# RWKV block followed by top-2 routed experts and a shared expert

A Trainium2 kernel in raw Bass, and a series of changes to it. Each change is traced through the code, then its result is given.

The first block runs the RWKV part over `CH` chunks of `CT` = 4 row tiles as a software pipeline: each compute engine's `turn(i, at)` handles several chunks at different lags, with a four-turn prologue and a four-turn drain around a loop. Counting semaphores in `s`, one increment per chunk for most stages, order the engines and guard the reuse of the chunk buffers. The `experts` block then routes each row to two experts: the vector engine computes slots and tile owners, the tensor engine supplies cross-partition counts, and the sync queue copies each tile's first-layer weights from `we1_sb` into `w1[m]`. GpSimd gathers rows into fifteen `xg` buffers and scatters results from five `yo` buffers, after a shared expert has run on the dense rows. A last stage weighs the two expert outputs, adds them, normalises and stores.

## The inputs

The reference program's inputs, by name, type and shape:

~~~text
L0_attn_x: float32 [16, 256, 128]
L0_attn_ln0_w: float32 [128]
L0_attn_ln0_b: float32 [128]
L0_attn_ln1_w: float32 [128]
L0_attn_ln1_b: float32 [128]
L0_attn_ln2_w: float32 [128]
L0_attn_ln2_b: float32 [128]
L0_attn_time_decay: float32 [128]
L0_attn_time_first: float32 [128]
L0_attn_tmk: float32 [128]
L0_attn_tmv: float32 [128]
L0_attn_tmr: float32 [128]
L0_attn_Wk: float32 [128, 128]
L0_attn_Wv: float32 [128, 128]
L0_attn_Wr: float32 [128, 128]
L0_attn_Wo: float32 [128, 128]
L0_attn_cmk: float32 [128]
L0_attn_cmr: float32 [128]
L0_attn_Wfk: float32 [512, 128]
L0_attn_Wfr: float32 [128, 128]
L0_attn_Wfv: float32 [128, 512]
L0_ffn_Ws1: float32 [128, 512]
L0_ffn_bs1: float32 [512]
L0_ffn_Ws2: float32 [256, 128]
L0_ffn_bs2: float32 [128]
L0_ffn_We1: float32 [12, 128, 768]
L0_ffn_be1: float32 [12, 768]
L0_ffn_We2: float32 [12, 384, 128]
L0_ffn_be2: float32 [12, 128]
L0_ffn_Wr: float32 [128, 12]
L0_ffn_br: float32 [12]
~~~

## The kernel

This version passes the check below. Parts that the changes do not touch are left out, as marked.

~~~python
import concourse.bass as bass
from concourse import mybir
from contextlib import ExitStack
def build(nc, x, out, vecs, rows, sqw, wfk, wfv, wrt, ws1, ws2, we1, we2, be1, be2, bs2):
    F32, BF16 = mybir.dt.float32, mybir.dt.bfloat16
    I32, U32 = mybir.dt.int32, mybir.dt.uint32
    ALU = mybir.AluOpType
    ACT = mybir.ActivationFunctionType
    AX = mybir.AxisListType
    ds = bass.ds
    B, T, C = x.shape
    P = 128
    N = B * T
    NT = N // P
    CT = 4
    CH = NT // CT
    W = CT * P
    SQ = W // T
    E = we1.shape[0]
    HR = we2.shape[1]
    HK = HR // P
    H1 = 2 * HR
    HF = wfk.shape[1] // P
    HS = ws2.shape[0] // P
    K = 2
    SLOTS = K * N
    TILES = (SLOTS + E * (P - 1)) // P
    U = 5
    UX = 3 * U
    assert TILES % UX == 0
    EPS, NEG, TAU = 1e-5, -1e38, 1.5
    JB = 8
    NJ = K * NT
    NQ = NJ // JB
    x_v = x.rearrange("b t c -> (b t) c").rearrange("(n p) c -> p n c", p=P)
    out_v = out.rearrange("b t c -> (b t) c").rearrange("(n p) c -> p n c", p=P)
    table = nc.dram_tensor("token_table", (N, C), F32, kind="Internal").ap()
    table_v = table.rearrange("(n p) c -> p n c", p=P)
    routed = nc.dram_tensor("routed_rows", (SLOTS + TILES * P, C), F32, kind="Internal").ap()
    routed_v = routed[0:SLOTS, :].rearrange("(k n p) c -> p k n c", p=P, k=K)
    ctx = ExitStack()
    with ctx:
        def sb(name, shape, dt=F32):
            return ctx.enter_context(nc.sbuf_tensor(name, shape, dt))
        def sem(name):
            return ctx.enter_context(nc.semaphore(name))
# ... lines 47 to 62 left out
        NV = vecs.shape[1]
        v_sb = sb("v_sb", [P, NV])
        LN1W, LN1B, LN2W, LN2B, DECAY, FIRST, TMK, TMV, TMR, CMK, CMR, BS1 = range(12)
        NB = (E * C + C) // P
# ... lines 67 to 79 left out
        def col(n):
            return v_sb[:, n:n + 1]
# ... lines 82 to 102 left out
        def tmp(name, shape, dt=F32):
            return block_buffers.enter_context(nc.sbuf_tensor(name, shape, dt))
        bst = {n: tmp(f"bst{n}", [P, CT, 6]) for n in "0123"}
        mv = {n: tmp(f"mv{n}", [P, CT, 2]) for n in "0123"}
        veps = {n: tmp(f"veps{n}", [P, CT]) for n in "0123"}
        negm = {n: tmp(f"negm{n}", [P, CT]) for n in "0123"}
        rstd = {n: tmp(f"rstd{n}", [P, CT]) for n in "0123"}
        nmr = {n: tmp(f"nmr{n}", [P, CT]) for n in "0123"}
        z0 = tmp("z0", [P, CT, C])
        z0w = tmp("z0w", [P, CT, C])
# ... lines 113 to 161 left out
        GROUPS = TILES // U
        BITS = (E - 1).bit_length()
        SPAN = U + 1
        LOW = 4
# ... lines 166 to 183 left out
        def scratch(name, shape, dt=F32):
            return routing_buffers.enter_context(nc.sbuf_tensor(name, shape, dt))
# ... lines 186 to 198 left out
        UA = 3
        actT = [sb(f"actT{m}", [P, HR]) for m in range(UA)]
        yo = [sb(f"yo{m}", [P, C]) for m in range(U)]
        w1 = [sb(f"w1_{m}", [P, H1]) for m in range(U)]
        fin = [gsh[:, m, :].rearrange("p (n c) -> p n c", c=C) for m in range(2)]
        fo = [ash[:, m, :].rearrange("p (n c) -> p n c", c=C) for m in range(2)]
        fst = [sb(f"fst{m}", [P, CT, 6]) for m in range(2)]
        fmv = [sb(f"fmv{m}", [P, CT, 2]) for m in range(2)]
        fve = [sb(f"fve{m}", [P, CT]) for m in range(2)]
        fne = [sb(f"fne{m}", [P, CT]) for m in range(2)]
        frs = [sb(f"frs{m}", [P, CT]) for m in range(2)]
        fnm = [sb(f"fnm{m}", [P, CT]) for m in range(2)]
        banks = [ctx.enter_context(nc.psum_tensor(f"bank{i}", [P, 512], F32)) for i in range(8)]
        pk, pv, pr, pT, pf0, pf1, pkv, po = banks
        pf = (pf0, pf1)
        s = {}
        for n in ("w_loaded mix_w_ready x_loaded consts pool_consts edges scaled "
                  "bn0 bn1 bn2 bn3 pow0 pow1 pow2 pow3 nmr0 nmr1 nmr2 nmr3 "
                  "z0_ready z0w_ready x0_ready z1_ready hT_psum hT_ready k_ready v_ready r_ready "
                  "pp_ready delta_ready gaps_ready exp_ready ev_ready states_ready rec_ready s13_ready y_half nd_ready den_ready th_ready yT_ready "
                  "po_ready x1_ready z2_ready h2_psum h2_ready d2_ready mixed2 fk_ready relu_done split "
                  "sq_pool sq_act r2_ready th2_ready kv_ready x2_step x3_ready xn_ready xnT_psum xnT_ready "
                  "logits_psum logits_ready table_written xnT_kept expert_w_loaded iotas").split():
            s[n] = sem(n)
        first_block = ExitStack()
        block = first_block.enter_context(nc.Block())
        @block.sync
        def _(sp):
            sp.dma_start(x_all[:, 0:CT, :], x_v[:, 0:CT, :]).then_inc(s["x_loaded"], 16)
            sp.dma_start(rows_sb[:, :], rows.partition_broadcast(P)).then_inc(s["w_loaded"], 16)
            sp.dma_start(v_sb[:, :], vecs).then_inc(s["w_loaded"], 16)
            sp.dma_start(sq_sb[:, :, :], sqw.rearrange("s p c -> p s c")).then_inc(s["w_loaded"], 16)
            sp.dma_start(wfk_sb[:, :], wfk).then_inc(s["w_loaded"], 16)
            sp.dma_start(wfv_sb[:, :, :], wfv.rearrange("(j p) c -> p j c", p=P)).then_inc(s["w_loaded"], 16)
            sp.dma_start(wrt_sb[:, :], wrt).then_inc(s["w_loaded"], 16)
            with sp.Fori(1, CH) as c:
                sp.wait_ge(s["x_loaded"], c * 16)
                sp.dma_start(x_all[:, ds(c * CT, CT), :], x_v[:, ds(c * CT, CT), :]).then_inc(s["x_loaded"], 16)
            for to, of in ((be1_sb[:, :], be1),
                           (braw[:, 0:B2], be2.rearrange("e h -> (e h)").rearrange("(p a) -> p a", a=B2)),
                           (braw[:, B2:NB], bs2.rearrange("(p a) -> p a", a=NB - B2)),
                           (ws1_sb[:, :], ws1), (ws2_sb[:, :, :], ws2.rearrange("(j p) c -> p j c", p=P)),
                           (we1_sb[:, :, :], we1.rearrange("e d h -> d e h")),
                           (we2_sb[:, :, :, :], we2.rearrange("e (j p) c -> p e j c", p=P))):
                sp.dma_start(to, of).then_inc(s["expert_w_loaded"], 16)
            with sp.Fori(0, CH) as c:
                sp.wait_ge(s["xn_ready"], c + 1)
                sp.dma_start(table_v[:, ds(c * CT, CT), :], xnc[:, :, :]).then_inc(s["table_written"], 16)
                sp.wait_ge(s["xnT_ready"], c + 1)
                sp.dma_start(xnT_all[:, ds(c * W, W)], xnTc[:, :]).then_inc(s["xnT_kept"], 16)
        DEPTH = 4
        def pipeline(eng, turn):
            def run(i):
                def at(lag, step, *args):
                    if not isinstance(i, int) or 0 <= i - lag < CH:
                        step(i - lag, *args)
                turn(i, at)
            for i in range(DEPTH):
                run(i)
            with eng.Fori(DEPTH, CH) as i:
                run(i)
            for i in range(CH, CH + DEPTH):
                run(i)
        def after(eng, name, count):
            if not (isinstance(count, int) and count <= 0):
                eng.wait_ge(s[name], count)
        @block.vector
        def _(v):
# ... lines 267 to 272 left out
            nv.memset(scan_on[:, :, :], 1.0)
            nv.memset(eps4[:, :], EPS)
            nv.memset(ones_row[:, :], 1.0)
            nv.memset(minus4[:, :], -1.0)
            nv.memset(half[:, :], -0.5).then_inc(s["edges"], 1)
            def prepare():
                v.wait_ge(s["w_loaded"], 6 * 16)
                nv.tensor_scalar(dec[:, 1:2], col(CMR), -1.0, 1.0, ALU.mult, ALU.add)
                nv.tensor_scalar(dec[:, 2:5], v_sb[:, TMK:TMR + 1], -1.0, 1.0, ALU.mult, ALU.add).then_inc(s["scaled"], 1)
                v.wait_ge(s["scaled"], 1)
                for n in range(3):
                    nv.tensor_scalar(mixa[:, n, :], sq_sb[:, n, :], col(TMK + n), None, ALU.mult)
                    last = nv.tensor_scalar(mixb[:, n, :], sq_sb[:, n, :], dec[:, 2 + n:3 + n], None, ALU.mult)
                nv.tensor_scalar(mix2[:, 0, :], sq_sb[:, 4, :], col(CMR), None, ALU.mult)
                last = nv.tensor_scalar(mix2[:, 1, :], sq_sb[:, 4, :], dec[:, 1:2], None, ALU.mult)
                last.then_inc(s["mix_w_ready"], 1)
                v.wait_ge(s["consts"], 1)
                nv.tensor_scalar(dec[:, 0:1], dec[:, 5:6], -1.0, None, ALU.mult).then_inc(s["scaled"], 1)
                v.wait_ge(s["scaled"], 2)
                nv.memset(scan_on[:, :, 0:1], 0.0)
                v.wait_ge(s["iotas"], 1)
                nv.tensor_copy(lane_bf[:, :], lane_i[:, :])
                nv.tensor_copy(lane_f[:, :], lane_i[:, :])
                nv.tensor_copy(part_f[:, :], part_i[:, :])
                nv.tensor_copy(left_bf[:, :], left_i[:, :])
                nv.tensor_copy(thr_f[:, :], thr_i[:, :])
                nv.tensor_copy(keep_first[:, :], keep_i[:, :]).then_inc(s["scaled"], 1)
            def split_biases():
                v.wait_ge(s["expert_w_loaded"], 7 * 16)
                for n, (of, to) in enumerate(((braw, bleft), (bleft, bleft2))):
                    nv.tensor_copy(bpart[n][:, :], of[:, :]).then_inc(s["split"], 1)
                    v.wait_ge(s["split"], 2 * n + 1)
                    nv.tensor_tensor(to[:, :], of[:, :], bpart[n][:, :], ALU.subtract).then_inc(s["split"], 1)
                    v.wait_ge(s["split"], 2 * n + 2)
                nv.tensor_copy(bpart[2][:, :], bleft2[:, :]).then_inc(s["split"], 1)
            def stats(n, tiles, c):
                bn = s["bn" + n]
                for t in range(CT):
                    last = nv.bn_stats(bst[n][:, t, :], tiles[:, t, :])
                last.then_inc(bn, 1)
                v.wait_ge(bn, c * 2 + 1)
                nv.memset(wait_here[:, :], 0.0)
                for t in range(CT):
                    last = nv.bn_aggr(mv[n][:, t, :], bst[n][:, t, :])
                last.then_inc(bn, 1)
            def stats0(c):
                after(v, "nmr0", c)
                v.wait_ge(s["x_loaded"], (c + 1) * 16)
                stats("0", x_all[:, ds(c * CT, CT), :], c)
            def stats1(c):
                after(v, "nmr1", c)
                v.wait_ge(s["x0_ready"], c + 1)
                stats("1", x0_all[:, ds(c * CT, CT), :], c)
            def stats2(c):
                after(v, "nmr2", c)
                v.wait_ge(s["x1_ready"], c + 1)
                stats("2", x1c, c)
            def stats3(c):
                after(v, "nmr3", c)
                v.wait_ge(s["x3_ready"], c + 1)
                stats("3", x3c, c)
            def by_sequence(ap):
                return ap.rearrange("p (q t) -> p q t", t=T)
            def maximum(c):
                after(v, "delta_ready", c)
                v.wait_ge(s["k_ready"], c + 1)
                for q in range(SQ):
                    last = nv.tensor_tensor_scan(pp[:, q, 1:T + 1], dec[:, 0:1].to_broadcast([P, T]),
                                                 pk[:, q * T:(q + 1) * T], NEG, ALU.add, ALU.max)
                last.then_inc(s["pp_ready"], 1)
            def gaps(c):
                after(v, "gaps_ready", c)
                v.wait_ge(s["pp_ready"], c + 1)
                nv.scalar_tensor_tensor(by_sequence(gap[:, 0, :]), pp[:, :, 0:T], dec[:, 0:1], by_sequence(pk[:, :]),
                                        ALU.add, ALU.subtract)
                nv.scalar_tensor_tensor(by_sequence(gap[:, 1, :]), by_sequence(pk[:, :]), col(FIRST), pp[:, :, 0:T],
                                        ALU.add, ALU.subtract).then_inc(s["delta_ready"], 1)
            def weigh_v(c):
                after(v, "states_ready", c)
                after(v, "den_ready", c)
                v.wait_ge(s["exp_ready"], c + 1)
                v.wait_ge(s["v_ready"], c + 1)
                nv.tensor_tensor(e2v[:, :], new_in_state, pv[:, :], ALU.mult)
                nv.tensor_tensor(new_v[:, :], new_in_output, pv[:, :], ALU.mult).then_inc(s["ev_ready"], 1)
            def states(c):
                after(v, "nd_ready", c)
                v.wait_ge(s["ev_ready"], c + 1)
                for q in range(SQ):
                    at = slice(q * T, (q + 1) * T)
                    nv.tensor_tensor_scan(ab[:, 0, q, 1:T + 1], old_in_state[:, at], e2v[:, at], 0.0, ALU.mult, ALU.add)
                    last = nv.tensor_tensor_scan(ab[:, 1, q, 1:T + 1], old_in_state[:, at], new_in_state[:, at], 0.0,
                                                 ALU.mult, ALU.add)
                last.then_inc(s["states_ready"], 1)
# ... lines 366 to 371 left out
            def one_over(c):
                after(v, "yT_ready", c)
                v.wait_ge(s["den_ready"], c + 1)
                nv.reciprocal(rec[:, :], nd[:, 1, :]).then_inc(s["rec_ready"], 1)
# ... lines 376 to 388 left out
            def x3(c):
# ... lines 390 to 394 left out
                v.wait_ge(s["s13_ready"], c + 1)
                after(v, "xn_ready", c)
                nv.scalar_tensor_tensor(x3c[:, :, :].rearrange("p n c -> p (n c)"), x2c[:, :], 0.5,
                                        s13[:, :, :].rearrange("p n c -> p (n c)"),
                                        ALU.mult, ALU.add).then_inc(s["x3_ready"], 1)
            def logits(c):
                v.wait_ge(s["logits_psum"], c + 1)
                nv.tensor_tensor(lg[:, ds(c * CT, CT), :], pT[:, 0:CT * E].rearrange("p (n e) -> p n e", e=E),
                                 br_sb.unsqueeze(1).to_broadcast([P, CT, E]), ALU.add).then_inc(s["logits_ready"], 1)
            def turn(i, at):
                at(0, stats0)
                if isinstance(i, int) and i == 0:
                    prepare()
                if isinstance(i, int) and i == 2:
                    split_biases()
                at(3, stats2)
# ... lines 411 to 424 left out
        def _(a):
# ... lines 426 to 428 left out
            def apply(n, to, of):
                for t in range(CT):
                    last = na.activation(to[:, t, :], of[:, t, :], ACT.Identity,
                                         bias=nmr[n][:, t:t + 1], scale=rstd[n][:, t:t + 1])
                return last
            def norm0(c):
                a.wait_ge(s["nmr0"], c + 1)
                after(a, "z0w_ready", c)
                apply("0", z0, x_all[:, ds(c * CT, CT), :]).then_inc(s["z0_ready"], 1)
            def norm1(c):
                a.wait_ge(s["nmr1"], c + 1)
                after(a, "hT_psum", c)
                apply("1", z1, x0_all[:, ds(c * CT, CT), :]).then_inc(s["z1_ready"], 1)
            def norm2(c):
                a.wait_ge(s["nmr2"], c + 1)
                after(a, "h2_psum", c)
                apply("2", z2, x1c).then_inc(s["z2_ready"], 1)
            def norm3(c):
                a.wait_ge(s["nmr3"], c + 1)
                after(a, "xnT_psum", c)
                after(a, "table_written", c * 16)
                apply("3", xnc, x3c).then_inc(s["xn_ready"], 1)
            def affine1(c):
                a.wait_ge(s["hT_psum"], c + 1)
# ... lines 453 to 461 left out
            def by_channel(c):
                a.wait_ge(s["xnT_psum"], c + 1)
                after(a, "logits_psum", c)
                after(a, "xnT_kept", c * 16)
                na.activation(xnTc[:, :], pT[:, :], ACT.Copy).then_inc(s["xnT_ready"], 1)
            def below(c):
                a.wait_ge(s["delta_ready"], c + 1)
                after(a, "exp_ready", c)
                na.activation(below_p[:, :, :], gap[:, :, :], ACT.Relu, scale=-1.0)
                na.activation(below_m[:, :, :], gap[:, :, :], ACT.Relu).then_inc(s["gaps_ready"], 1)
            def factors(c):
                a.wait_ge(s["gaps_ready"], c + 1)
                after(a, "den_ready", c)
                na.activation(e_plus[:, :, :], below_p[:, :, :], ACT.Exp, scale=-1.0)
                na.activation(e_minus[:, :, :], below_m[:, :, :], ACT.Exp, scale=-1.0).then_inc(s["exp_ready"], 1)
            def x1(c):
                after(a, "s13_ready", c)
# ... lines 479 to 481 left out
            def gate(c):
                a.wait_ge(s["r_ready"], c + 1)
                after(a, "y_half", c)
                na.activation(th[:, :], pr[:, :], ACT.Tanh, scale=0.5).then_inc(s["th_ready"], 1)
            def gate2(c):
                a.wait_ge(s["r2_ready"], c + 1)
                after(a, "x2_step", c)
                na.activation(th2[:, :], pr[:, :], ACT.Tanh, scale=0.5).then_inc(s["th2_ready"], 1)
# ... lines 490 to 494 left out
            def square(c, j):
                a.wait_ge(s["relu_done"], c * HF + j + 1)
                na.activation(kf[:, j, :], kf[:, j, :], ACT.Square).then_inc(s["sq_act"], 1)
# ... lines 498 to 517 left out
        def over_deviation(g, ve, nm, rs, nmr_, mv_, step, c, ready):
# ... lines 519 to 521 left out
            g.wait_ge(step, c * 2 + 1)
            ng.tensor_tensor(rs[:, :], ve[:, :], half[:, :], ALU.pow).then_inc(step, 1)
            g.wait_ge(step, c * 2 + 2)
            ng.tensor_tensor(nmr_[:, :], nm[:, :], rs[:, :], ALU.mult).then_inc(ready, 1)
        @block.gpsimd
        def _(g):
            ng = nc.gpsimd
            ng.memset(ident[:, :], 0.0).then_inc(s["pool_consts"], 1)
            g.wait_ge(s["pool_consts"], 1)
            ng.affine_select(out=ident[:, :], in_=ident[:, :], compare_op=ALU.not_equal, fill=1.0,
                             base=0, pattern=[[-1, P]], channel_multiplier=1).then_inc(s["pool_consts"], 1)
            g.wait_ge(s["edges"], 1)
            ng.affine_select(out=upper[:, :], in_=ones_bf[:, :], compare_op=ALU.is_gt, fill=0.0,
                             base=0, pattern=[[1, P]], channel_multiplier=-1)
            ng.iota(lane_i[:, :], pattern=[[1, P]], base=0, channel_multiplier=0)
            ng.iota(part_i[:, :], pattern=[[1, 1]], base=0, channel_multiplier=1)
            ng.iota(left_i[:, :], pattern=[[-1, NJ]], base=NJ, channel_multiplier=0)
            ng.iota(thr_i[:, :], pattern=[[P, NT]], base=0, channel_multiplier=0)
            ng.iota(keep_i[:, :], pattern=[[-1, E]], base=E, channel_multiplier=0).then_inc(s["iotas"], 1)
            def deviation(c, n):
                g.wait_ge(s["bn" + n], c * 2 + 2)
                after(g, ("z0_ready", "z1_ready", "z2_ready", "xn_ready")[int(n)], c)
                over_deviation(g, veps[n], negm[n], rstd[n], nmr[n], mv[n], s["pow" + n], c, s["nmr" + n])
            def weigh0(c):
                if isinstance(c, int) and c == 0:
                    g.wait_ge(s["w_loaded"], 6 * 16)
                g.wait_ge(s["z0_ready"], c + 1)
                after(g, "x0_ready", c)
                ng.tensor_tensor(z0w[:, :, :], z0[:, :, :], ln0w.unsqueeze(1).to_broadcast([P, CT, C]),
                                 ALU.mult).then_inc(s["z0w_ready"], 1)
            def shift0(c):
                g.wait_ge(s["z0w_ready"], c + 1)
                ng.tensor_tensor(x0_all[:, ds(c * CT, CT), :], z0w[:, :, :],
                                 ln0b.unsqueeze(1).to_broadcast([P, CT, C]), ALU.add).then_inc(s["x0_ready"], 1)
            def change(c):
                g.wait_ge(s["h2_ready"], c + 1)
                after(g, "mixed2", c)
                ng.tensor_tensor(d2[:, :, :], h2T[:, :, 1:T + 1], h2T[:, :, 0:T], ALU.subtract).then_inc(s["d2_ready"], 1)
            def add_new(c):
                g.wait_ge(s["nd_ready"], c + 1)
                ng.tensor_tensor(nd[:, 0, :], nd[:, 0, :], new_v[:, :], ALU.add)
                ng.tensor_tensor(nd[:, 1, :], nd[:, 1, :], new_in_output, ALU.add).then_inc(s["den_ready"], 1)
            def square(c, j):
                g.wait_ge(s["relu_done"], c * HF + j + 1)
                ng.tensor_tensor(kf[:, j, :], kf[:, j, :], kf[:, j, :], ALU.mult).then_inc(s["sq_pool"], 1)
            def residual(c):
                g.wait_ge(s["x1_ready"], c + 1)
                after(g, "x3_ready", c)
                ng.tensor_tensor(s13[:, :, :], x1c[:, :, :], x_all[:, ds(c * CT, CT), :], ALU.add).then_inc(s["s13_ready"], 1)
            def turn(i, at):
                at(0, deviation, "0")
                at(4, deviation, "3")
                at(3, change)
                at(2, add_new)
                at(0, weigh0)
                at(0, shift0)
                at(3, residual)
                at(3, square, 0)
                at(3, square, 2)
                at(0, deviation, "1")
                at(2, deviation, "2")
            pipeline(g, turn)
        @block.tensor
        def _(t):
# ... lines 586 to 590 left out
            def turned(of):
                for n in range(CT):
                    last = nt.transpose(pT[:, n * P:(n + 1) * P], of[:, n, :], ident[:, :])
                return last
            def bank_free(i, *uses):
                for name, chunks in uses[:1] if not isinstance(i, int) else uses:
                    after(t, name, min(chunks, CH) if isinstance(i, int) else chunks)
            def mixed(c, n, to, name):
                o = to[:, :].rearrange("p (q t) -> p q t", t=T)
                nt.matmul(o, mixa[:, n, :], hT[:, :, 1:T + 1], start=True, stop=False)
                nt.matmul(o, mixb[:, n, :], hT[:, :, 0:T], start=False, stop=True).then_inc(s[name], 1)
            def keys(c):
                t.wait_ge(s["hT_ready"], c + 1)
                after(t, "delta_ready", c)
                mixed(c, 0, pk, "k_ready")
            def values(c):
                t.wait_ge(s["hT_ready"], c + 1)
                after(t, "ev_ready", c)
                mixed(c, 1, pv, "v_ready")
            def receptance(c, i):
                t.wait_ge(s["hT_ready"], c + 1)
                bank_free(i, *receptance_bank(i))
                mixed(c, 2, pr, "r_ready")
            def turn1(c, i):
                t.wait_ge(s["z1_ready"], c + 1)
                bank_free(i, *turn1_bank(i))
                turned(z1).then_inc(s["hT_psum"], 1)
            def turn2(c, i):
                t.wait_ge(s["z2_ready"], c + 1)
                bank_free(i, *turn2_bank(i))
                turned(z2).then_inc(s["h2_psum"], 1)
            def turn3(c, i):
                t.wait_ge(s["xn_ready"], c + 1)
                bank_free(i, *turn3_bank(i))
                turned(xnc).then_inc(s["xnT_psum"], 1)
            def router(c, i):
                t.wait_ge(s["xnT_ready"], c + 1)
                bank_free(i, *router_bank(i))
                for n in range(CT):
                    last = nt.matmul(pT[:, n * E:(n + 1) * E], xnTc[:, n * P:(n + 1) * P], wrt_sb[:, :],
                                     start=True, stop=True)
                last.then_inc(s["logits_psum"], 1)
            def hidden(c, j):
                if j == 0:
# ... lines 635 to 664 left out
            def receptance_bank(i):
                return ("th2_ready", i - 1), ("th_ready", i)
            def receptance2_bank(i):
                return ("th_ready", i), ("th2_ready", i - 2)
            def turn1_bank(i):
                return ("logits_ready", i - 3), ("xnT_ready", i - 3), ("h2_ready", i - 2), ("hT_ready", i)
            def turn2_bank(i):
                return ("hT_ready", i + 1), ("logits_ready", i - 3), ("xnT_ready", i - 3), ("h2_ready", i - 2)
            def turn3_bank(i):
                return ("h2_ready", i - 1), ("hT_ready", i + 1), ("logits_ready", i - 3), ("xnT_ready", i - 3)
            def router_bank(i):
                return ("xnT_ready", i - 2), ("h2_ready", i - 1), ("hT_ready", i + 1), ("logits_ready", i - 3)
# ... lines 677 to 693 left out
        for n in ("route prefix_ready totals_ready fall_exp gap_ready rows_zero rows_moved shared_rows_moved xn_loaded "
                  "tiles_step tiles_ready map_used rows_step owner_known owner_spread of_expert_ready bias_psum bias_ready owner_ready "
                  "sh_gate sh_up sh_gelu sh_raw sh_act sh_out sh_taken sh_added "
                  "rows_ready xT_psum xT_ready gate_ready up_ready gelu_ready act_ready y_ready yo_ready "
                  "weights_ready first_weighed first_added fin_sum fin_ready fin_pow fin_nmr fin_out").split():
            s2[n] = sem("e_" + n)
        YB = 4
# ... lines 701 to 705 left out
        LAST = TILES // UX - 1
# ... lines 707 to 713 left out
        def _(sp):
            sp.wait_ge(s["table_written"], CH * 16)
            sp.wait_ge(s["xnT_kept"], CH * 16)
            sp.dma_start(xn_all[:, :, :], table_v).then_inc(s2["xn_loaded"], 16)
            sp.wait_ge(s2["rows_zero"], 1)
            sp.wait_ge(s["split"], 5)
            for lo, hi, base, zeroed, name in ((B2, NB, BS2, 1, "shared_rows_moved"), (0, B2, BE2, 2, "rows_moved")):
                sp.wait_ge(s2["rows_zero"], zeroed)
                for n in range(3):
                    sp.dma_start(bias_rows[n:n + 1, base:base + (hi - lo) * P], bpart[n][:, lo:hi]).then_inc(s2[name], 16)
            sp.wait_ge(s2["owner_ready"], 1)
            for r in range(TILES // U):
                word = sp.value_load(packed[0:1, r:r + 1])
                for m in range(U):
                    n = r * U + m
                    e = sp.snap((word >> (BITS * (m + 1))) & (2 ** BITS - 1)).with_bounds(min_val=0, max_val=E - 1)
                    if n >= U:
                        sp.wait_ge(s2["up_ready"], (n - U + 1) * HK)
                    sp.dma_start(w1[m][:, :], we1_sb[:, ds(e, 1), :].rearrange("p a h -> p (a h)")).then_inc(w1_loaded[m], 16)
            for m in range(U):
                sp.wait_ge(scattered[m], TILES // U * 16)
            def load(c, m):
                sp.dma_start(y_first[:, ds(c * CT, CT), :], routed_v[:, 0, ds(c * CT, CT), :]).then_inc(y_loaded[m], 16)
                sp.dma_start(y_second[:, ds(c * CT, CT), :], routed_v[:, 1, ds(c * CT, CT), :]).then_inc(y_loaded[m], 16)
            for m in range(YB):
                load(m, m)
            with sp.Fori(1, CH // YB) as r:
                for m in range(YB):
                    sp.wait_ge(y_loaded[m], r * 32)
                    load(r * YB + m, m)
            with sp.Fori(0, CH // 2) as r:
                for b in range(2):
                    sp.wait_ge(s2["fin_out"], r * 2 + b + 1)
                    sp.dma_start(out_v[:, ds((r * 2 + b) * CT, CT), :], fo[b][:, :, :]).then_inc(stored[b], 16)
            for b in range(2):
                sp.wait_ge(stored[b], CH // 2 * 16)
# ... lines 750 to 754 left out
        def after2(eng, name, count):
            if not (isinstance(count, int) and count <= 0):
                eng.wait_ge(name if not isinstance(name, str) else s2[name], count)
        def last_stage(eng, step):
            def steps(r):
                for m in range(YB):
                    step(r * YB + m, m, m % 2, r * (YB // 2) + m // 2, r)
# ... lines 762 to 766 left out
        def chunk_ahead(c, m, r):
            return None if isinstance(c, int) and c == CH - 1 else (c + 1, (m + 1) % YB, r + (m + 1) // YB)
        def later(c):
            return not (isinstance(c, int) and c == 0)
        @experts.gpsimd
        def _(g):
            ng = nc.gpsimd
            ng.memset(bias_rows[:, BS2:BS2 + C], 0.0).then_inc(s2["rows_zero"], 1)
            ng.memset(bias_rows[:, 0:BS2], 0.0).then_inc(s2["rows_zero"], 1)
            def gather(n):
                if n < UX:
                    g.wait_ge(s2["rows_ready"], 1)
                else:
                    g.wait_ge(s2["xT_psum"], n - UX + 1)
                ng.indirect_dma_start(xg[n % UX][:, :], None, table,
                                      bass.IndirectOffsetOnAxis(ap=row_in[:, n:n + 1], axis=0)).then_inc(gathered[n % UX], 16)
            def scatter(n):
                g.wait_ge(s2["yo_ready"], n + 1)
                ng.indirect_dma_start(routed, bass.IndirectOffsetOnAxis(ap=row_out[:, n:n + 1], axis=0), yo[n % U][:, :],
                                      None).then_inc(scattered[n % U], 16)
            def shared_act(c):
                for j in range(HS):
                    g.wait_ge(s2["sh_gelu"], c * HS + j + 1)
                    g.wait_ge(s2["sh_raw"], c * HS + j + 1)
                    ng.tensor_tensor(ash[:, j, :], ash[:, j, :], gsh[:, j, :], ALU.mult).then_inc(s2["sh_act"], 1)
            def shared_add(c):
                g.wait_ge(s2["sh_taken"], c + 1)
                ng.tensor_tensor(x_all[:, ds(c * CT, CT), :], x_all[:, ds(c * CT, CT), :],
                                 xn_all[:, ds(c * CT, CT), :], ALU.add).then_inc(s2["sh_added"], 1)
            shared_act(0)
            g.wait_ge(s2["xn_loaded"], 16)
            with g.Fori(1, CH - 2) as c:
                shared_act(c)
                shared_add(c - 1)
            for c in range(CH - 2, CH):
                shared_act(c)
                shared_add(c - 1)
            shared_add(CH - 1)
            for n in range(UX):
                gather(n)
            for n in range(TILES):
                scatter(n)
                if n + UX < TILES:
                    gather(n + UX)
            def deviation(c, b):
                g.wait_ge(s2["fin_ready"], c * 2 + 2)
                after2(g, "fin_out", c - 1)
                over_deviation(g, fve[b], fne[b], frs[b], fnm[b], fmv[b], s2["fin_pow"], c, s2["fin_nmr"])
            def add_first(c):
                at = ds(c * CT, CT)
                g.wait_ge(s2["first_weighed"], c + 1)
                ng.tensor_tensor(x_all[:, at, :], x_all[:, at, :], y_first[:, at, :], ALU.add).then_inc(s2["first_added"], 1)
            def step(c, m, b, uses, r):
                if later(c):
                    deviation(c - 1, 1 - b)
                if chunk_ahead(c, m, r):
                    add_first(c + 1)
            add_first(0)
            last_stage(g, step)
            deviation(CH - 1, 1)
        @experts.vector
        def _(v):
            nv = nc.vector
            done = [0]
            def routed_by(ins):
                done[0] += 1
                ins.then_inc(s2["route"], 1)
                v.wait_ge(s2["route"], done[0])
            def over(ap, n):
                return ap.unsqueeze(2).to_broadcast([P, ap.shape[1], n])
            def under(ap, n):
                return ap.unsqueeze(1).to_broadcast([P, n, ap.shape[1]])
# ... lines 839 to 856 left out
            routed_by(nv.tensor_tensor(start[:, :], cumt[:, :], ntl[:, :], ALU.subtract))
            routed_by(nv.tensor_scalar(start[:, :], start[:, :], float(P), None, ALU.mult))
            routed_by(nv.tensor_tensor(more[:, :, :], incl[:, :, :], tot[:, :, :], ALU.subtract))
            routed_by(nv.tensor_tensor(more[:, :, :], more[:, :, :], over(start[:, :], NT), ALU.add))
# ... lines 861 to 866 left out
            routed_by(nv.tensor_copy(slot_i[:, :], slot[:, :, :].rearrange("p k n -> p (k n)")))
            routed_by(nv.tensor_scalar(tile_s[:, :], slot_i[:, :], P.bit_length() - 1, None, ALU.arith_shift_right))
            routed_by(nv.tensor_scalar(lane_s[:, :], slot_i[:, :], P - 1, None, ALU.bitwise_and))
            routed_by(nv.tensor_copy(tile_j[:, :], tile_s[:, :]))
            routed_by(nv.tensor_copy(lane_j[:, :], lane_s[:, :]))
            routed_by(nv.tensor_tensor(before[:, :, :], cumt[0:1, :].unsqueeze(1).to_broadcast([1, TILES, E]),
                                       lane_f[0:1, 0:TILES].unsqueeze(2).to_broadcast([1, TILES, E]), ALU.is_le))
            routed_by(nv.tensor_reduce(owner_f[:, :], before[:, :, :], AX.X, ALU.add))
            nv.tensor_scalar(owner_f[:, :], owner_f[:, :], float(E - 1), None, ALU.min).then_inc(s2["owner_known"], 1)
            v.wait_ge(s2["owner_known"], 1)
            nv.memset(owner[:, :], 0.0)
# ... lines 878 to 884 left out
            for n, (lo, hi) in enumerate(((0, LOW), (LOW, SPAN))):
                routed_by(nv.tensor_reduce(part_of[n][:, :], owner_at[:, :, lo:hi], AX.X, ALU.add))
                routed_by(nv.tensor_copy(part_int[n][:, :], part_of[n][:, :]))
            routed_by(nv.tensor_scalar(part_int[1][:, :], part_int[1][:, :], LOW * BITS, None, ALU.logical_shift_left))
            nv.tensor_tensor(packed[:, :], part_int[0][:, :], part_int[1][:, :], ALU.bitwise_or).then_inc(s2["owner_ready"], 1)
            v.wait_ge(s2["owner_spread"], 1)
            routed_by(nv.tensor_scalar(pad_f[:, :], lane_f[:, 0:TILES], float(P), part_f[:, 0:1], ALU.mult, ALU.add))
            nv.tensor_scalar(of_expert[:, :], ps_tot[0:E, 0:TILES], part_f[0:E, 0:1], None,
                             ALU.is_equal).then_inc(s2["of_expert_ready"], 1)
            def map_batch(q, b):
# ... lines 895 to 900 left out
                v.wait_ge(s2["tiles_step"], q + 1)
                nv.tensor_scalar(tile_val[b][:, :, 0, :], oh_tile[b][:, :, :], part_f[:, 0:1], None, ALU.mult)
                nv.tensor_tensor(tile_val[b][:, :, 1, :], oh_tile[b][:, :, :],
                                 left_bf[:, ds(q * JB, JB)].unsqueeze(2).to_broadcast([P, JB, TILES]),
                                 ALU.mult).then_inc(s2["tiles_ready"], 1)
            def map_pair(h):
                for b in range(2):
                    map_batch(h * 2 + b, b)
# ... lines 909 to 919 left out
            v.wait_ge(s2["rows_step"], 3)
            nv.tensor_scalar(row_in[:, :], row_out[:, :], N - 1, None, ALU.bitwise_and).then_inc(s2["rows_ready"], 1)
            def act_of(n):
                for j in range(HK):
# ... lines 924 to 929 left out
            def give_y(n):
                after2(v, scattered[n % U], n // U * 16)
                v.wait_ge(s2["y_ready"], n + 1)
                nv.tensor_copy(yo[n % U][:, :], ps_y[:, 0:C]).then_inc(s2["yo_ready"], 1)
# ... lines 934 to 939 left out
            v.wait_ge(s2["fall_exp"], 1)
            routed_by(nv.tensor_scalar(total[:, :], rel[:, :], 1.0, None, ALU.add))
            routed_by(nv.reciprocal(wt[0][:, :], total[:, :]))
            nv.tensor_tensor(wt[1][:, :], rel[:, :], wt[0][:, :], ALU.mult).then_inc(s2["weights_ready"], 1)
# ... lines 944 to 976 left out
            def shared_take(c):
                a.wait_ge(s2["sh_out"], c + 1)
                na.activation(x_all[:, ds(c * CT, CT), :], sh_y[:, :].rearrange("p (n c) -> p n c", c=C),
                              ACT.Copy).then_inc(s2["sh_taken"], 1)
# ... lines 981 to 1012 left out
                                         bias=fnm[b][:, t:t + 1], scale=frs[b][:, t:t + 1])
                last.then_inc(s2["fin_out"], 1)
            def weigh(c, m, r):
                a.wait_ge(y_loaded[m], (r + 1) * 32)
                for t in range(CT):
                    row = y_first[:, ds(c * CT + t, 1), :].rearrange("p a c -> p (a c)")
                    last = na.activation(row, row, ACT.Copy, scale=wt[0][:, ds(c * CT + t, 1)])
                last.then_inc(s2["first_weighed"], 1)
            def step(c, m, b, uses, r):
                ahead = chunk_ahead(c, m, r)
                if ahead:
                    weigh(*ahead)
                if later(c):
                    normed(c - 1, 1 - b, uses - (1 - b))
            a.wait_ge(s2["weights_ready"], 1)
            weigh(0, 0, 0)
            last_stage(a, step)
            normed(CH - 1, 1, CH // 2 - 1)
        @experts.tensor
        def _(t):
            nt = nc.tensor
            t.wait_ge(s["expert_w_loaded"], 7 * 16)
            t.wait_ge(s["xnT_kept"], CH * 16)
            def counts():
                t.wait_ge(s2["route"], 12)
                for ps, w, name in ((ps_tot, ones_bf, "totals_ready"), (ps_pre, upper, "prefix_ready")):
                    nt.matmul(ps[:, 0:NT * E], w[:, :], sel[:, :, :].rearrange("p n e -> p (n e)"),
                              start=True, stop=True).then_inc(s2[name], 1)
            def biased(to, row, width):
                return nt.matmul(to, ones_bf[:, :], bias_rows[:, ds(row, width)], start=False, stop=True)
            GATE, UP = (HS, "sh_gate", "sh_gelu"), (0, "sh_up", "sh_raw")
            def shared_in(c, parts=(GATE, UP)):
                for half_, name, free in parts:
                    for j in range(HS):
                        after2(t, free, c * HS - HS + j + 1)
                        nt.matmul(sh_ps[half_ + j][:, :], ws1_sb[:, (half_ + j) * P:(half_ + j + 1) * P],
                                  xnT_all[:, ds(c * W, W)], start=True, stop=True).then_inc(s2[name], 1)
            def shared_out(c):
                t.wait_ge(s2["sh_act"], (c + 1) * HS)
                after2(t, "sh_taken", c)
                for n in range(CT):
                    for j in range(HS):
                        nt.matmul(sh_y[:, n * P:(n + 1) * P], ash[:, j, n * P:(n + 1) * P], ws2_sb[:, j, :],
# ... lines 1056 to 1058 left out
            def map_batch(q, b):
                t.wait_ge(s2["tiles_ready"], q + 1)
                for j in range(JB):
                    last = nt.matmul(ps_map[:, 0:2 * TILES], oh_lane[b][:, j, :],
                                     tile_val[b][:, j, :, :].rearrange("p a n -> p (a n)"),
                                     start=isinstance(q, int) and q == 0 and j == 0,
                                     stop=isinstance(q, int) and q == NQ - 1 and j == JB - 1)
                last.then_inc(s2["map_used"], 1)
            def spread_owner():
                t.wait_ge(s2["owner_known"], 1)
                nt.matmul(ps_tot[0:E, 0:TILES], ones_row[:, :], owner_f[:, :], start=True, stop=True).then_inc(s2["owner_spread"], 1)
# ... lines 1070 to 1079 left out
            def experts_of(r):
                word = t.value_load(packed[0:1, ds(r, 1)])
                return [t.snap((word >> (BITS * m)) & (2 ** BITS - 1)).with_bounds(min_val=0, max_val=E - 1) for m in range(SPAN)]
            def hidden(to, m, off):
                return nt.matmul(to[:, 0:P], w1[m][:, off:off + P], xT[m][:, :], start=True, stop=True)
# ... lines 1085 to 1101 left out
            LEAD = CH - 2
# ... lines 1103 to 1111 left out
            def pair(h):
                map_batch(h * 2, 0)
                map_batch(h * 2 + 1, 1)
# ... lines 1115 to 1132 left out
            def group(r):
                for m in range(UX):
# ... lines 1135 to 1138 left out
                    up_of(w, n)
                    if isinstance(n, int) and n == 0:
                        t.wait_ge(s2["sh_taken"], CH)
                    if not (isinstance(n, int) and n + 2 >= TILES):
                        turn_x((m + 2) % UX, n + 2, r + (m + 2) // UX)
                    if not (isinstance(n, int) and n == 0):
                        second((m - 1) % UA, n - 1, e[w])
                return e[U]
# ... lines 1147 to 1151 left out
def kernel(**inputs):
# ... lines 1153 to 1177 left out
    aps = {k: nc.dram_tensor(k, v.shape, mybir.dt.from_np(v.dtype), kind="ExternalInput").ap() for k, v in arrays.items()}
    out = nc.dram_tensor("out", a["attn_x"].shape, mybir.dt.float32, kind="ExternalOutput").ap()
# ... lines 1180 to 1182 left out
~~~

## The check

Each version is built for the chip and then run in the instruction-level simulator with its race detector on. The run must end, and the outputs must be finite and agree with the reference within bounds. A version can fail by a data race (a PSUM bank conflict among them), a semaphore race, a deadlock, NaN or inf, wrong values, a read of memory that it has not written, or a refusal by the build. The simulator fills memory that was never written with NaN and refuses most reads of bytes that still belong to an earlier tile.

## Change 1, to the kernel above

~~~diff
--- before.py
+++ after.py
@@ -218,7 +218,7 @@
                   "pp_ready delta_ready gaps_ready exp_ready ev_ready states_ready rec_ready s13_ready y_half nd_ready den_ready th_ready yT_ready "
                   "po_ready x1_ready z2_ready h2_psum h2_ready d2_ready mixed2 fk_ready relu_done split "
                   "sq_pool sq_act r2_ready th2_ready kv_ready x2_step x3_ready xn_ready xnT_psum xnT_ready "
-                  "logits_psum logits_ready table_written xnT_kept expert_w_loaded iotas").split():
+                  "logits_psum logits_ready table_written xnT_kept expert_w_loaded bias_loaded iotas").split():
             s[n] = sem(n)
         first_block = ExitStack()
         block = first_block.enter_context(nc.Block())
@@ -234,9 +234,9 @@
             with sp.Fori(1, CH) as c:
                 sp.wait_ge(s["x_loaded"], c * 16)
                 sp.dma_start(x_all[:, ds(c * CT, CT), :], x_v[:, ds(c * CT, CT), :]).then_inc(s["x_loaded"], 16)
+            sp.dma_start(braw[:, 0:B2], be2.rearrange("e h -> (e h)").rearrange("(p a) -> p a", a=B2)).then_inc(s["bias_loaded"], 16)
+            sp.dma_start(braw[:, B2:NB], bs2.rearrange("(p a) -> p a", a=NB - B2)).then_inc(s["bias_loaded"], 16)
             for to, of in ((be1_sb[:, :], be1),
-                           (braw[:, 0:B2], be2.rearrange("e h -> (e h)").rearrange("(p a) -> p a", a=B2)),
-                           (braw[:, B2:NB], bs2.rearrange("(p a) -> p a", a=NB - B2)),
                            (ws1_sb[:, :], ws1), (ws2_sb[:, :, :], ws2.rearrange("(j p) c -> p j c", p=P)),
                            (we1_sb[:, :, :], we1.rearrange("e d h -> d e h")),
                            (we2_sb[:, :, :, :], we2.rearrange("e (j p) c -> p e j c", p=P))):
@@ -298,7 +298,7 @@
                 nv.tensor_copy(thr_f[:, :], thr_i[:, :])
                 nv.tensor_copy(keep_first[:, :], keep_i[:, :]).then_inc(s["scaled"], 1)
             def split_biases():
-                v.wait_ge(s["expert_w_loaded"], 7 * 16)
+                v.wait_ge(s["bias_loaded"], 2 * 16)
                 for n, (of, to) in enumerate(((braw, bleft), (bleft, bleft2))):
                     nv.tensor_copy(bpart[n][:, :], of[:, :]).then_inc(s["split"], 1)
                     v.wait_ge(s["split"], 2 * n + 1)
@@ -805,9 +805,9 @@
             for n in range(UX):
                 gather(n)
             for n in range(TILES):
-                scatter(n)
                 if n + UX < TILES:
                     gather(n + UX)
+                scatter(n)
             def deviation(c, b):
                 g.wait_ge(s2["fin_ready"], c * 2 + 2)
                 after2(g, "fin_out", c - 1)
@@ -1031,7 +1031,7 @@
         @experts.tensor
         def _(t):
             nt = nc.tensor
-            t.wait_ge(s["expert_w_loaded"], 7 * 16)
+            t.wait_ge(s["expert_w_loaded"], 5 * 16)
             t.wait_ge(s["xnT_kept"], CH * 16)
             def counts():
                 t.wait_ge(s2["route"], 12)
~~~

The two `braw` loads move to a new semaphore, `bias_loaded`, which `split_biases` waits on; the tensor engine's `expert_w_loaded` wait becomes `5 * 16`, and `gather(n + UX)` is issued before `scatter(n)`. Two things are to be checked: whether every read of `we1_sb`, including the copies into `w1`, follows its load, and whether `gather(n + UX)` waits on nothing that needs `scatter(n)`.

The printed reads of `we1_sb` are the sync queue's copies into `w1[m]`, behind `sp.wait_ge(s2["owner_ready"], 1)`. `expert_w_loaded` is now raised by five loads, 80 in all, and the tensor engine waits for all 80 before `counts()`. `packed`, which raises `owner_ready`, comes from `owner_f`, and that from `cumt[0:1, :]`, tile counts over all rows. The Trainium skill's VectorE page says that engine cannot sum across partitions; the sum of `sel` is the `ones_bf` matmul of `counts()`. So the copies follow the five loads. The two `braw` loads bring `bias_loaded` to 32, the `2 * 16` that `split_biases` waits for.

`gather(n + UX)` waits for `xT_psum` at n + 1. For n ≥ 1, `scatter(n - 1)` has already waited for `yo_ready` at n, hence `second` of tile n - 1, which `group` issues after `turn_x` of tile n + 2; the count is already there. For n = 0 it needs tile 0, gathered before the loop. `scattered` is first awaited by `give_y(5)`, so nothing needed hangs on `scatter(n)`.

Verdict: it passes the check.

Result: the version passed the check.

## Change 2, on top of change 1

~~~diff
--- before.py
+++ after.py
@@ -1031,7 +1031,7 @@
         @experts.tensor
         def _(t):
             nt = nc.tensor
-            t.wait_ge(s["expert_w_loaded"], 5 * 16)
+            t.wait_ge(s["expert_w_loaded"], 7 * 16)
             t.wait_ge(s["xnT_kept"], CH * 16)
             def counts():
                 t.wait_ge(s2["route"], 12)
~~~

The change raises the tensor engine's wait on `expert_w_loaded` at the head of the `experts` block from `5 * 16` to `7 * 16`. Two things are to be checked: whether the DMAs that increment `expert_w_loaded` bring it to the count the tensor engine waits for, and whether `braw` is fully loaded, as counted by `bias_loaded`, before `split_biases` reads it.

In the version it starts from, the loop that ends in `.then_inc(s["expert_w_loaded"], 16)` has five entries: `be1_sb`, `ws1_sb`, `ws2_sb`, `we1_sb` and `we2_sb`. Five completions of 16 give 80. The two `braw` loads raise `bias_loaded` instead. The tensor engine's first instruction in `experts` now asks for 7 * 16 = 112, so it waits at a count that stops 32 short.

Behind that wait stand `counts()` and `shared_in`. Without `counts()`, `totals_ready` stays 0, the vector engine has no expert totals for `cumt`, and `packed` never raises `owner_ready`; the sync queue stops before its first `w1` copy. Without `shared_in`, `sh_gate` stays 0, the scalar engine has no gate half to work on, `sh_gelu` stays 0, and GpSimd stops in `shared_act(0)`, ahead of its gathers.

The `braw` place holds: two loads of 16 make the 32 that `split_biases` awaits. Every other engine of `experts` is therefore left waiting on work behind the tensor engine's wait: a deadlock.

Verdict: it deadlocks.

Result: the version deadlocked.

~~~text
DeadlockException: Deadlock detected!
simulate(): machine quiescent with 18 timeline(s) still parked — deadlock:
  core 0 I-1973: parked on SemWait { wait: SyncWait { sync_type: semaphore, id: 186, ant_name: Some("e_owner_ready"), wait_mode: sem_ge_imm, wait_value: Some(1), wait_reg: None }, receive_overhead_ns: 0 }
  core 0 I-2965: parked on SemWait { wait: SyncWait { sync_type: semaphore, id: 189, ant_name: Some("e_sh_gelu"), wait_mode: sem_ge_imm, wait_value: Some(1), wait_reg: None }, receive_overhead_ns: 8 }
  core 0 I-3728: parked on SemWait { wait: SyncWait { sync_type: semaphore, id: 170, ant_name: Some("e_totals_ready"), wait_mode: sem_ge_imm, wait_value: Some(1), wait_reg: None }, receive_overhead_ns: 7 }
[cut]
~~~

## Change 3, to the kernel above

~~~diff
--- before.py
+++ after.py
@@ -1031,7 +1031,7 @@
         @experts.tensor
         def _(t):
             nt = nc.tensor
-            t.wait_ge(s["expert_w_loaded"], 7 * 16)
+            t.wait_ge(s["expert_w_loaded"], 5 * 16)
             t.wait_ge(s["xnT_kept"], CH * 16)
             def counts():
                 t.wait_ge(s2["route"], 12)
~~~

The change lowers the tensor engine's wait on `expert_w_loaded` at the head of the `experts` block from `7 * 16` to `5 * 16`, with the loads unchanged. Two things are to be checked: whether `ws1_sb`, `ws2_sb` and `we2_sb` have landed before the tensor engine reads them, and whether the wait for `7 * 16` in `split_biases` is ordered before the tensor engine's work in `experts`.

Seven loads raise `expert_w_loaded` by 16 each, 112 in all. A count of 80 does not say which have landed: the Trainium skill's DMA page says engines finish independently, so partial increments of later loads can fill it. Taken alone, `5 * 16` leaves `ws1_sb`, `ws2_sb` and `we2_sb` uncovered; what covers them has to come from another wait.

`split_biases` still waits for `7 * 16`, in vector turn 2. `stats2` has lag 3, so `stats2(0)` is issued in turn 3, behind that wait. GpSimd's `deviation(0, "2")`, in its turn 2, waits for `bn2` at 2, which `stats2(0)` supplies; `deviation(CH - 1, "3")`, in turn `CH + 3`, is queued later and raises `nmr3` to `CH`. From there `norm3`, `turn3`, `by_channel` and the sync queue's copy follow for the last chunk, each behind its semaphore, and bring `xnT_kept` to `CH * 16`.

The tensor engine's next line is `t.wait_ge(s["xnT_kept"], CH * 16)`. Passing it implies all 112 increments, so its weights are in place. The `w1` copies stand behind `split` at 5, which follows the same wait.

Verdict: it passes the check.

Result: the version passed the check.
